# A change to a kernel

A Trainium2 kernel in Tile. Each change is traced through the code before it is run; then its result is given, and at the end why.

## The inputs

From the reference program:

~~~python
kernel_name = 'mk_gnn_preln_d1_gnn_r16_673c24'
~~~

The reference program's inputs, by name, type and shape:

~~~text
x: float32 [1024, 512]
src: int32 [16384]
dst: int32 [16384]
L0_gnn_cond: float32 [16, 256, 512]
L0_gnn_bn_w: float32 [512]
L0_gnn_bn_b: float32 [512]
L0_gnn_gcn_in_w: float32 [512, 512]
L0_gnn_gcn_in_b: float32 [512]
L0_gnn_gcn_out_w: float32 [512, 512]
L0_gnn_gcn_out_b: float32 [512]
L0_gnn_Wq: float32 [4, 512, 512]
L0_gnn_Wk: float32 [4, 512, 512]
L0_gnn_Wv: float32 [4, 512, 512]
L0_gnn_Wo: float32 [4, 512, 512]
L0_gnn_ln2_w: float32 [4, 512]
L0_gnn_ln2_b: float32 [4, 512]
L0_gnn_ln3_w: float32 [4, 512]
L0_gnn_ln3_b: float32 [4, 512]
L0_gnn_geglu_w: float32 [4, 512, 4096]
L0_gnn_geglu_b: float32 [4, 4096]
L0_gnn_ffo_w: float32 [4, 2048, 512]
L0_gnn_ffo_b: float32 [4, 512]
~~~

## The kernel

This version passes the check below. Parts that the changes do not touch are left out, as marked.

~~~python
from contextlib import ExitStack, contextmanager, nullcontext
from itertools import islice
import concourse.bass as bass
import concourse.tile as tile
from concourse import mybir
from concourse.masks import make_identity
from concourse._compat import with_exitstack
F32 = mybir.dt.float32
F16 = mybir.dt.float16
BF16 = mybir.dt.bfloat16
F32R = mybir.dt.float32r
I32 = mybir.dt.int32
# ... lines 13 to 48 left out
):
# ... lines 50 to 54 left out
    L = Wq.shape[0]
# ... lines 56 to 58 left out
    NB = N // P
    KC = D // P
# ... lines 61 to 68 left out
    slots = ctx.enter_context(tc.tile_pool(name="slots", bufs=35))
# ... lines 70 to 74 left out
    psum = ctx.enter_context(tc.tile_pool(name="psum", bufs=8, space=bass.MemoryType.PSUM))
    @contextmanager
    def waiting_for(ins, engine):
        traced = nc.cur_bb.bb.instructions
        n = len(traced)
        yield
        for i in traced[n:]:
            if i.engine == engine:
                tc.add_manual_dep(i, ins.ins.name, mybir.DependencyInfo(
                    mybir.DependencyClass.Sync, mybir.DependencyReason.DATA))
# ... lines 85 to 88 left out
        before = next((i for i in reversed(traced) if i.engine == engine), None)
# ... lines 90 to 97 left out
    def behind_traced(*engines):
        traced = nc.cur_bb.bb.instructions
        n = len(traced)
        last = {e: next(i for i in reversed(traced) if i.engine == e) for e in engines}
        yield
        for i in traced[n:]:
            if i.engine in last:
                tc.add_manual_dep(i, last[i.engine].name, mybir.DependencyInfo(
                    mybir.DependencyClass.NoSync, mybir.DependencyReason.DATA))
    def bank(name):
        return psum.tile([P, 512], F32, tag="bank", name=name)
# ... lines 109 to 111 left out
        return slots.tile([P, 2, 512], F32, tag="slot", name=name)
    def slots_of(n, name):
        return [slot(f"{name}_{i}") for i in range(n)]
    def load_w(w2d, name):
        w = slots_of(2, name)
        for i in range(2):
            load_w.last = nc.sync.dma_start(
# ... lines 119 to 131 left out
    def rsqrt(var, name, eps=0.0):
        k = var.shape[1]
        def t(n, dtype=F32):
            return small.tile([P, k], dtype, tag=f"rs_{n}{k}", name=f"{n}_{name}",
                              bufs=4 if k == 1 or n == "y" else 2)
        v = t("v")
        rsqrt.first = nc.vector.tensor_scalar(v, var, float(eps), None, OP.add)
        y = t("y")
        nc.vector.tensor_scalar(y.bitcast(I32), v.bitcast(I32), -0.5, RSQRT_SEED, OP.mult, OP.add)
        for third in (True, False):
            a, b, y2 = t("a"), t("b"), t("y")
            nc.vector.scalar_tensor_tensor(a, y, -0.5, v, OP.mult, OP.mult)
            if third:
                nc.vector.scalar_tensor_tensor(b, a, CUBIC, y, OP.mult, OP.mult)
                c = t("c")
                nc.vector.scalar_tensor_tensor(c, b, 2.5 / CUBIC, b, OP.add, OP.mult)
                nc.vector.scalar_tensor_tensor(y2, c, 1.875, y, OP.add, OP.mult)
            else:
                nc.vector.tensor_tensor(b, a, y, OP.mult)
                rsqrt.last = nc.vector.scalar_tensor_tensor(y2, b, 1.5, y, OP.add, OP.mult)
            y = y2
        return y
# ... lines 154 to 158 left out
    def deviations(mv, name):
        return rsqrt(mv.rearrange("p (n c) -> p n c", c=2)[:, :, 1], name, EPS)
# ... lines 161 to 167 left out
    def scaled(xts, mv, rstd, name, to=None):
        xns = []
        for i, xt in enumerate(xts):
            xn = to[i] if to else t512(f"xn_{name}_{i}")
            scaled.last = nc.vector.tensor_scalar(xn, xt, mv[:, 2 * i:2 * i + 1],
# ... lines 173 to 177 left out
    def transposed(t, name, each=lambda ins: ins):
        pt = bank(f"tr_{name}")
        for k in range(4):
            transposed.last = each(nc.tensor.transpose(pt[:, k * P:(k + 1) * P],
# ... lines 182 to 205 left out
    def turn_cond(g, by=(0, 1), each=lambda ins: ins):
        t = slots_of(2, f"ct_0_{g}")
        for i, ctile in enumerate(raw_conds.pop(g)):
            pt = four(transposed(ctile, f"cond_{g}_{i}", each))
            for k in range(2):
# ... lines 211 to 213 left out
                else:
                    nc.scalar.copy(to, of)
        raw_x[0, g] = t
    raw_conds, raw_x = {}, {}
# ... lines 218 to 254 left out
    def right_parts(x, name, room=None):
        parts = [slots_of(len(x), f"{n}_{name}") for n in ("bh", "bl", "bs")]
        for i, (h, l, s, x) in enumerate(zip(*parts, x)):
            nc.scalar.mul(twelve_bits(h), x, INWARD / TINY)
            for k in range(2):
# ... lines 260 to 266 left out
                else:
                    right_parts.last = nc.vector.scalar_tensor_tensor(
                        twelve_bits(s)[:, k, :], hk, -TINY, lk, OP.mult, OP.add)
        return parts
    def split_cond(g, behind=None):
        if g < NG:
            conds[g] = [[], [], []]
            for i, x in enumerate(raw_x.pop((0, g))):
                with tc.issue_after(behind.ins) if behind and i else nullcontext():
# ... lines 276 to 279 left out
    def plain(to, left, c, right, of=range(KC)):
        for k in of:
            nc.tensor.matmul(to, left[k // 2][:, k % 2, c * P:(c + 1) * P],
                             right[k // 2][:, k % 2, :], start=k == 0, stop=k == KC - 1)
    class Twelve:
# ... lines 285 to 296 left out
        def begin(self):
            self.bank = bank(self.name)
            self.multiply(0, True, False)
            self.multiply(1, False, True)
            nc.scalar.mul(self.bank, self.bank, 1.0 + TINY)
        def end(self):
# ... lines 303 to 305 left out
            else:
                nc.scalar.copy(self.to(), self.bank)
    def staggered(units, beside):
        for i, u in enumerate(units):
            u.begin()
# ... lines 311 to 332 left out
    gp = graph.enter_context(tc.tile_pool(name="graph", bufs=1))
# ... lines 334 to 341 left out
    raw_wk = load_w(Wk[0], "wk_0")
    fetch_cond(1)
    w_in = load_w(gcn_in_w, "w_in")
    raw_wv = load_w(Wv[0], "wv_0")
# ... lines 346 to 353 left out
    at = 0
# ... lines 355 to 375 left out
    first = gp.tile([P, 2], F32, name="first")
    nc.vector.scalar_tensor_tensor(first[:, 0:1], tid, float(STEP), side[:, 0:1], OP.mult,
                                   OP.subtract)
    nc.vector.scalar_tensor_tensor(first[:, 0:1], first[:, 0:1], 0.0, win[:, 1:2], OP.max, OP.min)
    nc.vector.tensor_tensor(first[:, 1:2], first[:, 0:1], win[:, 0:1], OP.add)
# ... lines 381 to 390 left out
    nc.vector.tensor_scalar(edges_f[:, 1, :], edges_f[:, 1, :], first[:, 0:1], None, OP.subtract)
# ... lines 392 to 395 left out
    nc.vector.tensor_tensor(outside[:, 0:1], ends[:, 0:1], first[:, 0:1], OP.is_lt)
    outside_last = nc.vector.tensor_tensor(outside[:, 1:2], ends[:, 1:2], first[:, 1:2], OP.is_ge)
# ... lines 398 to 407 left out
    nc.scalar.copy(edges_t, pe[:, :2 * P].rearrange("p (a b) -> p a b", a=2))
# ... lines 409 to 415 left out
    nc.scalar.copy(cols, pc[:, :n_cols])
    nc.scalar.copy(gcols, pg[:, :P])
    ids_made = nc.scalar.copy(ids, ids_f)
    (_, load_act, load_pe, load_dve, _), (unsorted,) = nc.values_load_multi_w_load_instructions(total_out, min_val=0,
                                                                   max_val=2 * P)
    with tc.issue_after(load_pe.ins), tc.issue_after(load_act.ins):
        turn_cond(0, (0, 0))
    cond_turned = transposed.last
    h0T = [slots_of(2, f"h0T{i}") for i in range(2)]
    with tc.issue_after(outside_last.ins):
        mean, root = moments(xb, "x", x_mean.rearrange("p a b -> p (a b)"))
    with tc.issue_after(numbered.ins):
        nc.gpsimd.tensor_copy(x_root, root)
    for nb, xn in enumerate(scaled(xb, mean, root, "x", xb)):
        with tc.issue_after(cond_turned.ins):
            pt = transposed(xn, f"x{nb}")
        c0 = (nb % 4) * P
        for k in range(2):
            with tc.issue_after(ids_made.ins):
# ... lines 435 to 443 left out
    brs = rsqrt(bmv[:, :, 1], "bn", EPS)
# ... lines 445 to 481 left out
    pdeg = bank("deg")
    HALF = P // 2
    def degrees(d, of, part):
# ... lines 485 to 488 left out
        degrees.last = nc.tensor.matmul(pdeg[:, d:d + 1], of_d, ones, start=True, stop=True,
                                        skip_group_check=True)
    def low_hot(t, name):
        hot = gp.tile([P, P], BF16, tag="low", name=name, bufs=5)
        nc.vector.tensor_scalar(hot, ids[:, :P], low_t[:, t:t + 1], None, OP.is_equal)
        return hot
    def low_hots(t, n):
        off = gp.tile([P, n, P], BF16, tag="off", name=f"off_{t}", bufs=2)
        for i in range(n):
            nc.scalar.activation(off[:, i, :], ids[:, :P], AF.Abs, bias=minus_low[:, t + i:t + i + 1])
        nc.scalar.activation(off, off, AF.Relu, bias=1.0, scale=-1.0)
        return [off[:, i, :] for i in range(n)]
    acc, counted, lows = {}, {}, {}
    def touched(t):
        f = first_of[t]
        return range(f // HALF, (f + win_of[t] - 1) // HALF + 1)
    def count(t):
        if t % 8 == 0:
            lows.update(zip(range(t + 4, t + 8), low_hots(t + 4, 4)))
        low = lows.pop(t) if t in lows else low_hot(t, f"lo_{t}")
        of_t = gp.tile([P, NB * WIN], BF16, tag="hot", name=f"hot_{t}", bufs=10)[:, :NB * win_of[t]]
        nc.vector.tensor_scalar(of_t, ids[:, :NB * win_of[t]], key_t[:, t:t + 1], None, OP.is_equal)
        hot = of_t.rearrange("p (s n) -> p s n", s=NB)
        for j in touched(t):
            begun = j in acc
            if not begun:
                acc[j] = bank(f"cs_{j}")
            done = t + 1 == ET or j not in touched(t + 1)
            n0, n1 = max(first_of[t], j * HALF), min(first_of[t] + win_of[t], (j + 1) * HALF)
            to = acc[j].rearrange("p (s n) -> p s n", n=HALF)
            if done:
                nc.tensor.matmul(to[:, j // 2, :], ident_16,
                                 ident_16[:, j % 2 * HALF:(j % 2 + 1) * HALF],
                                 start=False, stop=False, skip_group_check=True)
            nc.tensor.matmul(to[:, :, n0 - j * HALF:n1 - j * HALF],
                             low, hot[:, :, n0 - first_of[t]:n1 - first_of[t]],
                             start=not begun, stop=done, skip_group_check=True)
            if done:
                nc.scalar.copy(counts[j // 2][:, :, j % 2 * HALF:(j % 2 + 1) * HALF], to)
                counted[j] = t
        for j, when in list(counted.items()):
            if t - when >= 8:
                if j % 2:
                    degrees(j // 2, C[j // 2], t512(f"part_{j // 2}"))
                del counted[j]
    def count_any():
        pe = bank("edges_any")
        for i, of in enumerate((edges_f[:, 2, :], high)):
            nc.tensor.transpose(pe[:, i * P:(i + 1) * P], of, ident)
        both = hall[:, 0, :2 * ET].rearrange("p (a t) -> p a t", a=2)
        nc.vector.tensor_copy(both, pe[:, :2 * P].rearrange("p (a b) -> p a b", a=2))
        masks = by_sources(hall[:, 1:3, :])
        for s in range(NB):
            nc.vector.tensor_scalar(masks[:, s, :], both[:, 1, :], float(s), None, OP.is_equal)
        for quarter in range(4):
            of = [bank(f"ca_{quarter}_{s}") for s in range(4)]
            n0 = quarter * 2 * P
            for t in range(ET):
                low = low_hot(t, f"la_{quarter}_{t}")
                for s in range(NB):
                    hot = gp.tile([P, 2 * P], BF16, tag="hot", name=f"ha_{quarter}_{t}_{s}",
                                  bufs=10)
                    nc.vector.tensor_scalar(hot, ids[:, n0:n0 + 2 * P], both[:, 0, t:t + 1],
                                            masks[:, s, t:t + 1], OP.is_equal, OP.mult)
                    c0 = s % 2 * 2 * P
                    nc.tensor.matmul(of[s // 2][:, c0:c0 + 2 * P], low, hot,
                                     start=(t == 0 and s % 2 == 0),
                                     stop=(t == ET - 1 and s % 2 == 1), skip_group_check=True)
            for q in range(2):
                d = 2 * quarter + q
                c0 = (d % 2 * 2 + q) * P
                nc.tensor.matmul(of[d // 2][:, c0:c0 + P], ident_16, ident_16,
                                 start=False, stop=True, skip_group_check=True)
            whole = [hall[:, 3:5, :], hall[:, 5:7, :]]
            for s in range(4):
                for i in range(2):
                    for q in range(2):
                        nc.scalar.copy(by_sources(whole[q])[:, 2 * s + i, :],
                                       of[s][:, (2 * i + q) * P:(2 * i + q + 1) * P])
            for q in range(2):
                d = 2 * quarter + q
                degrees(d, whole[q], hall[:, 7, :])
# ... lines 571 to 577 stand in the diff
        nc.sync.dma_start(hall, bass.AP(tensor=gcn_in_b.tensor, offset=gcn_in_b.offset,
                                        ap=[[0, P], [0, NB], [1, D]]))
    def add_left(left, rows, to, root, name):
        for d in range(NB):
            nc.sync.dma_start(left.rearrange("p a b -> p (a b)"), left_dram[d])
            pl = bank(f"left_{name}_{d}")
            for s in range(NB):
                of = by_sources(left)[:, s, :]
                nc.vector.tensor_scalar(of, of, root[:, s:s + 1], None, OP.mult)
                nc.tensor.matmul(pl, of, rows[s], start=(s == 0), stop=(s == NB - 1))
            nc.vector.scalar_tensor_tensor(to[d], pl, root[:, d:d + 1], to[d], OP.mult, OP.add)
    begin_h()
    hs_in = rows_of("hs_in")
    steps = (step for nb in range(NB)
             for step in project_steps(nb, h0T, w_in, "in",
                                       lambda nb, ph: nc.scalar.copy(hs_in[nb], ph)))
    turn_cond(1, (0, 0))
    begun = {n: slots_of(2, f"{n}_begun") for n in ("k0", "v0", "k1")}
    def begin(n, c, left, right):
        a = bank(f"begun_{n}_{c}")
        plain(a, left, c, right)
        nc.scalar.copy(begun[n][c // 2][:, c % 2, :], a)
    with tc.issue_after(shifted_last.ins):
        for c in range(2):
            begin("k0", c, raw_wk, raw_x[0, 0])
    with ExitStack() as behind:
        for begun_by in (scaled_last, shifted_last):
            behind.enter_context(tc.issue_after(begun_by.ins))
        for t in range(ET):
            if t % (ET // (NB * KC)) == 0:
                next(steps)
            count(t)
# ... lines 610 to 628 stand in the diff
        for ds in [(0, 1), *((d,) for d in range(2, NB))]:
            pa = [bank(f"agg_{name}_{d}") for d in ds]
            for s in range(NB):
                for d, to in zip(ds, pa):
                    for i, part in enumerate(parts):
                        nc.tensor.matmul(to, counts[d][:, s, :], part[s],
                                         start=(s == 0 and i == 0),
                                         stop=(s == NB - 1 and i == 1))
            for d, to in zip(ds, pa):
                emit(d, to)
    def aggregate_turned(pa, counts, parts, sources, half, stop):
        for k in range(KC):
            for s in sources:
                for i, part in enumerate(parts):
                    nc.tensor.matmul(pa[k], part[s][:, k * P:(k + 1) * P],
                                     counts[s][:, half * 512:(half + 1) * 512],
                                     start=s == 0 and i == 0,
                                     stop=stop and s == sources[-1] and i == 1,
                                     skip_group_check=True)
            yield k
    def add_left_turned(left, rows, pas):
        for d in range(NB):
            nc.sync.dma_start(left.rearrange("p a b -> p (a b)"), left_dram[d])
            c0 = d % 4 * P
            for k in range(KC):
                for part in rows:
                    for s in range(NB):
                        nc.tensor.matmul(pas[d // 4][k][:, c0:c0 + P],
                                         part[s][:, k * P:(k + 1) * P], by_sources(left)[:, s, :],
                                         start=False, stop=False, skip_group_check=True)
    graph.close()
    parts_pool = graph.enter_context(tc.tile_pool(name="parts", bufs=NB))
    high_rows = [parts_pool.tile([P, 512], F32, tag="high", name=f"high_{nb}") for nb in range(NB)]
    parts_in = of_twelve_bits(high_rows), of_twelve_bits(rows_of("hs_low"))
    for nb in range(NB):
        own, hi = hs_in[nb], high_rows[nb]
        if nb == NB - 1:
            nc.scalar.mul(own, own, root[:, nb:nb + 1])
            nc.scalar.copy(parts_in[0][nb], own)
            last_low = nc.gpsimd.tensor_tensor(parts_in[1][nb], own, hi, OP.subtract)
        else:
            nc.scalar.mul(parts_in[0][nb], own, root[:, nb:nb + 1])
            nc.vector.scalar_tensor_tensor(parts_in[1][nb], own, root[:, nb:nb + 1], hi,
                                           OP.mult, OP.subtract)
    nc.gpsimd.tensor_copy(dinv, root)
    def into_h(d, pa):
        nc.vector.scalar_tensor_tensor(h[d], pa, root[:, d:d + 1], h[d], OP.mult, OP.add)
    def acc_tile(name):
        return accs.tile([P, 512], F32, tag="acc", name=name)
    def turn(xn, to_halves, c0, wcol, bcol, name, by=(0, 1), each=lambda ins: ins):
        pt = transposed(xn, name, each)
        for k in range(KC):
            to = to_halves[k // 2][:, k % 2, c0:c0 + P]
            of = pt[:, k * P:(k + 1) * P]
            w, b = cols[:, wcol + k:wcol + k + 1], cols[:, bcol + k:bcol + k + 1]
            if by[k % 2]:
                nc.vector.tensor_scalar(to, of, w, b, OP.mult, OP.add)
            else:
                nc.scalar.activation(to, of, AF.Identity, bias=b, scale=w)
    def scores(l, g, qT, kT):
        c0 = (g % 4) * P
        probs = {}
        banks = [bank(f"sc_{l}_{g}_{u}") for u in range(4)]
        for c2 in range(2):
            for a in range(2):
                for j in range(2):
                    pj = slice(j * DH, (j + 1) * DH)
                    for b in range(2):
                        pin(nc.tensor.matmul(
                            banks[2 * c2 + j][b * NPG:(b + 1) * NPG, a * M:(a + 1) * M],
                            qT[g // 4][c2][pj, a, c0 + b * NPG:c0 + (b + 1) * NPG],
                            kT[c2][pj, a, b * M:(b + 1) * M], start=True, stop=True))
        nmax = {}
        def largest(u):
            if u < 4:
                nmax[u] = small.tile([P, 2], F32, tag="nmax", name=f"nmax_{l}_{g}_{u}")
                nc.vector.tensor_reduce(nmax[u], banks[u].rearrange("p (a m) -> p a m", a=2),
                                        AX.X, OP.max, negate=True)
        largest(0)
        largest(1)
        for u in range(4):
# ... lines 710 to 719 left out
            for a in range(2):
                scores.last = nc.vector.tensor_scalar(pr3[:, a, :], pr3[:, a, :], inv[:, a:a + 1],
# ... lines 722 to 724 left out
    def mix(l, g, probs, v, hooks, each=pin):
# ... lines 726 to 740 left out
        for c2 in range(2):
            pTs = []
            for j in range(2):
# ... lines 744 to 748 left out
                else:
                    nc.scalar.copy(pT, pt)
# ... lines 751 to 757 left out
        mix.last = nc.scalar.mul(twelve_bits(high), po, INWARD * TINY)
        def rest():
            nc.vector.scalar_tensor_tensor(twelve_bits(low), high, -1.0 / TINY, po, OP.mult, OP.add)
            mix.last = nc.vector.tensor_tensor(twelve_bits(third), high, low, OP.subtract)
            return parts
        return rest
    def attn_out(l, g, left, right, each=lambda ins: ins):
# ... lines 765 to 776 left out
    def out_parts(l, wo):
# ... lines 778 to 785 left out
        for k in range(2):
# ... lines 787 to 789 left out
            for i in range(2):
                out_parts.last = nc.vector.scalar_tensor_tensor(
# ... lines 792 to 801 left out
    def staged(l):
# ... lines 803 to 847 left out
        for j in range(KC):
            flow = split(j, fetch(j))
            for _ in range(2 if j < PLAIN else 4):
                yield
                with behind_traced(mybir.EngineType.DVE, mybir.EngineType.Activation):
# ... lines 853 to 911 left out
    def split_left(x, h, l, s, t):
# ... lines 913 to 916 left out
        for at in range(0, x.shape[-1], 512):
            h_at, l_at, s_at = (t[:, at:min(at + 512, x.shape[-1])] for t in (h, l, s.bitcast(F32R)))
            split_left.last = pin(t.tensor_tensor(s_at, h_at, l_at, OP.subtract))
            yield split_left.last
    def columns_of(t):
        return t.rearrange("p (b k c) -> p b k c", k=2, c=P)
    class Chunk:
# ... lines 924 to 935 left out
        def sums(self):
            a, b, last = (columns_of(x) for x in self.x)
            for to, x, y, op in ((a[:, 3], a[:, 2], b[:, 1], OP.add),
                                 (a[:, 2], a[:, 0], a[:, 2], OP.subtract),
                                 (a[:, 1], a[:, 3], a[:, 0], OP.subtract),
                                 (last[:, 0], b[:, 0], a[:, 1], OP.subtract)):
                pin(nc.gpsimd.tensor_tensor(to, x, y, op))
        def split_steps(self, low, t):
            if low:
                last = three_halves(f"gs2_{self.n}")
                all_to = [[t512(f"g{n}b_{self.n}") for n in "hls"],
                          [last[:, i * M:(i + 1) * M] for i in range(3)]]
# ... lines 948 to 970 left out
        def begin(self, i):
            to = self.banks[i] = bank(f"g{i}_{self.n}")
            self.multiply(i, 0, to, True, False)
            self.multiply(i, 1, to, False, True)
            return to
        def scale(self, i):
            to = self.begin(i)
            pin(nc.scalar.mul(to, to, 1.0 + TINY))
        def scale_onto(self, i, term):
            to = self.banks.get(i)
            if to is None:
                to = self.begin(i)
# ... lines 983 to 993 left out
        def end_first(self):
            self.s1 = acc_tile(f"gs1_{self.n}")
            pin(nc.scalar.copy(self.s1, self.end(0)))
        def steps(self, sum_next, begun=False):
# ... lines 998 to 1000 left out
            if not begun:
# ... lines 1002 to 1005 left out
            if not begun:
# ... lines 1007 to 1018 left out
            if begun:
                self.begin(2)
# ... lines 1021 to 1163 left out
    def scale_first(half, root):
        blocks = range(4 * half, 4 * half + 4)
        xns.update(zip(blocks, scaled([h[nb] for nb in blocks], mv_first[half], root,
                                      f"ln2_0_{4 * half}")))
        scale_first.last = scaled.last
    def scaled_by_act(blocks, mv, root, name):
        n = len(blocks)
        less = small.tile([P, 4], F32, tag="less", name=f"less_{name}", bufs=2)[:, :n]
        scaled_by_act.last = nc.vector.scalar_tensor_tensor(less, mv.rearrange("p (n c) -> p n c", c=2)[:, :, 0], -1.0,
                                       root, OP.mult, OP.mult)
        def scale(*which):
            for i in which or range(n):
                nb = blocks[i]
                xns[nb] = t512(f"xn_{name}_{nb}")
                nc.scalar.activation(xns[nb], h[nb], AF.Identity, bias=less[:, i:i + 1],
                                     scale=root[:, i:i + 1])
# ... lines 1180 to 1191 left out
    def turn_first(l, blocks, by=((0, 1),)):
# ... lines 1193 to 1198 left out
    wk = right_parts(raw_wk, "wk_0")
    split_cond(0)
    wv = right_parts(raw_wv, "wv_0")
# ... lines 1202 to 1209 left out
        for to, of in zip(again, c_dram):
# ... lines 1211 to 1240 left out
    with tc.issue_after(load_w.last.ins):
        for d in range(NB):
            nc.sync.dma_start(c_dram[:, :, d, :].rearrange("s p n -> p s n"), by_sources(C[d]))
    again = dinv_row = w_out = raw_wv = None
    for l in range(L):
# ... lines 1246 to 1250 left out
        else:
            root = deviations(mv_first[1], "ln2_0_4")
            for i in range(2):
                wq.high(i)
                with waiting_for(rsqrt.last, mybir.EngineType.Pool):
                    wq.rest(i)
            kTs[0], vs[0], kTs[1] = (begun[n] for n in ("k0", "v0", "k1"))
            units = keys(0, 0, wk, 2) + values(0, 0, wv, 1)
        def turn_some():
            nonlocal lnT, first_rows
            if l:
                lnT = [slots_of(2, f"ln2T_{l}_{i}") for i in range(2)]
                with in_order(mybir.EngineType.DVE):
# ... lines 1264 to 1270 left out
        def split_first(i):
            first_rows.high(i)
            with in_order(mybir.EngineType.DVE):
# ... lines 1274 to 1276 left out
        def turn_more(*blocks):
            with in_order(mybir.EngineType.DVE) if l else nullcontext():
# ... lines 1279 to 1282 left out
        def finish_more(i):
            with in_order(mybir.EngineType.DVE):
                more_rows.low(i)
                more_rows.third(i)
        def split_wq(i):
            wq.high(i)
            with in_order(mybir.EngineType.DVE):
# ... lines 1290 to 1292 left out
        if l:
            with in_order(mybir.EngineType.Activation):
                first = to_scale.pop()
                staggered(units, {0: lambda: split_wq(0), 1: lambda: first(0, 1),
                                  2: lambda: first(2, 3), 3: lambda: split_wq(1), 4: turn_some,
# ... lines 1298 to 1305 left out
        else:
            with in_order(mybir.EngineType.Activation), in_order(mybir.EngineType.DVE):
                staggered(units, {2: turn_some, 3: lambda: split_first(0),
                                  4: lambda: (split_first(1), first_rows.third(0),
                                              first_rows.third(1), scale_first(1, root))})
# ... lines 1311 to 1329 left out
        def ln3_norm(*blocks, behind=None):
            with tc.issue_after(behind.ins) if behind else nullcontext():
# ... lines 1332 to 1335 left out
        def ln3_turn(nb, by=(0, 1), each=lambda ins: ins):
# ... lines 1337 to 1354 left out
        def fetch_x(nb):
            if not fetched:
                fetched["bias"] = three_halves(f"bias_out_{l}")[:, :D]
                with waiting_for(scores.last, mybir.EngineType.SP):
# ... lines 1359 to 1369 left out
        def add_bias(t, *blocks):
            if not ffb:
                with waiting_for(scores.last, mybir.EngineType.SP):
# ... lines 1373 to 1376 left out
        def scale_kept():
            root = deviations(mv_kept, f"ln3_{l}_0")
            scaled_by_act(range(4), mv_kept, root, f"ln3_{l}")()
# ... lines 1380 to 1383 left out
        for g in range(NG - 2):
# ... lines 1385 to 1391 left out
            for i, u in enumerate(k):
                u.begin()
# ... lines 1394 to 1407 left out
            oT = mix(l, g, probs, vs.pop(g), (k[-1].end, v[0].begin))
            probs = scores(l, g + 1, qT, kTs.pop(g + 1))
            with tc.issue_after(scores.last.ins):
                oT = oT()
            if g in (1, 2):
                with tc.issue_after(scores.last.ins), \
                        waiting_for(scores.last, mybir.EngineType.Activation):
                    base_of(2 * l + g - 1)
            if l == 0:
                fetch_cond(g + 3)
                split_cond(g + 2, None if g else scores.last)
            v[1].begin()
# ... lines 1420 to 1422 left out
            v[2].begin()
# ... lines 1424 to 1429 left out
            v[3].begin()
# ... lines 1431 to 1444 left out
        last = l == L - 1
# ... lines 1446 to 1460 left out
        def split_right(i, x, at=None, pool=False):
# ... lines 1462 to 1490 left out
        with in_order(mybir.EngineType.DVE):
            k = keys(l, g + 1, wk)
            k[0].begin()
# ... lines 1494 to 1497 left out
            k[1].begin()
            ln3_turn(2, (1, 1), pin)
            ln3_turn(3, (0, 0), pin)
            k[2].begin()
            k[0].end()
            ln3_norm(g - 2, g - 1)
            k[3].begin()
# ... lines 1505 to 1507 left out
            oT = mix(l, g, probs, vs.pop(g), (
                k[-1].end, lambda: split_early(0), v[0].begin,
# ... lines 1510 to 1514 left out
            v[1].begin()
            v[0].end()
            ln3_turn(g - 2, (1, 1), pin)
            v[2].begin()
            v[1].end()
            ln3_turn(g - 1, (0, 0), pin)
            v[3].begin()
# ... lines 1522 to 1529 left out
        with in_order(mybir.EngineType.DVE):
# ... lines 1531 to 1540 left out
            units[0].begin()
# ... lines 1542 to 1549 left out
            units[1].begin()
# ... lines 1551 to 1553 left out
            units[2].begin()
            units[1].end()
            units[3].begin()
# ... lines 1557 to 1562 left out
            ready[0].begin(1)
# ... lines 1564 to 1595 left out
        units[0].begin()
        ready[0].end_first()
        fill(3)
        units[1].begin()
# ... lines 1600 to 1602 left out
        units[2].begin()
        units[1].end()
        fill(1)
        units[3].begin()
# ... lines 1607 to 1613 left out
        def split_rest(short, behind=None):
            long = begin_split(0, False)
            next(long, None)
            with waiting_for(behind or split_left.low, mybir.EngineType.Pool):
# ... lines 1618 to 1622 left out
        before, short = None, iter(())
        for r in range(R):
            f = Gated(l, r) if r else f_first
            for c in range(0 if r else PLAIN, KC):
# ... lines 1627 to 1649 left out
                if the_last:
                    with in_order(mybir.EngineType.Activation), in_order(mybir.EngineType.DVE), \
                            in_order(mybir.EngineType.Pool):
                        output.split(0, nc.gpsimd, lambda: split_rest(short, left_parts.low))
                    output.fetch(1)
                for step in range(3):
# ... lines 1656 to 1661 left out
                    if step == 2 and not before:
                        with in_order(mybir.EngineType.DVE):
                            add_bias(nc.vector, NG - 2, NG - 1)
                    if step == 1 and not before:
# ... lines 1666 to 1668 left out
                        with tc.issue_after(ready[-1].loaded.ins):
# ... lines 1670 to 1682 left out
        if last:
# ... lines 1684 to 1697 left out
        else:
            half = range(4), range(4, 8)
            wk, wv = [[], [], []], [[], [], []]
            def fetch_next():
                nonlocal raw_wk
                raw_wk = load_w(Wk[l + 1], f"wk_{l + 1}")
            def fetch_values():
                nonlocal raw_wv
                raw_wv = load_w(Wv[l + 1], f"wv_{l + 1}")
# ... lines 1707 to 1715 left out
            beside = {8: lambda: (fetch_next(), take_moments(l + 1, half[0], 0, 2)),
                      9: lambda: split_of(wk, raw_wk, "wk", 0),
                      10: lambda: split_of(wk, raw_wk, "wk", 1),
# ... lines 1719 to 1721 left out
                      14: lambda: split_of(wv, raw_wv, "wv", 0)}
        with in_order(mybir.EngineType.DVE):
# ... lines 1724 to 1731 left out
            if not last:
                split_of(wv, raw_wv, "wv", 1)
# ... lines 1734 to 1757 left out
        of, at = turned[nb // 4], slice(nb % 4 * P, (nb % 4 + 1) * P)
# ... lines 1759 to 1799 left out
~~~

## The check

Each version is built for the chip and then run in the instruction-level simulator with its race detector on. The run must end, and the outputs must be finite and agree with the reference within bounds. A version can fail by a data race, a semaphore race, a deadlock, NaN or inf, wrong values, a read of memory that it has not written, or a refusal by the build. The simulator fills memory that was never written with NaN and refuses most reads of bytes that still belong to an earlier tile. Tile gives a tile its slot at its first write; tiles of one tag take their slots in the order in which the code first writes them, while other ready work may be reordered; a deadlock over slots is found when the kernel is built. The race detector takes semaphore waits and drains, with what follows from them, as order. Queue order serves between TensorE's matmuls and transposes, except in the row-tile case below; on another engine it does not order a compute instruction's write after an earlier compute instruction's read, whatever the distance. It also counts as data races, when nothing orders them, two engines on one PSUM bank and 32-partition quadrant, reads included; two matmuls from different row tiles of one tiling mode into one bank and quadrant; and two Pool instructions in which different Q7 cores both read or both write the same 16 partitions, the cores being counted from each operand's start partition. A wait on an engine's compute instruction covers its earlier compute instructions. Most reads of SBUF or PSUM bytes last written under another tensor's name are refused, padding included.

## Change 1, to the kernel above

~~~diff
--- before.py
+++ after.py
@@ -571,7 +571,7 @@
                 nc.scalar.copy(C[d].bitcast(F32R), whole[q])
                 nc.vector.tensor_tensor(whole[q], whole[q], C[d], OP.subtract)
                 nc.sync.dma_start(left_dram[d].rearrange("p (a b) -> p a b", a=2), whole[q])
-        root = rsqrt(pdeg[:, :NB], "deg_any")
+        nc.vector.tensor_copy(root, rsqrt(pdeg[:, :NB], "deg_any"))
         begin_h()
         add_left(sums, hs_in, h, root, "in")
     def begin_h():
@@ -610,19 +610,18 @@
         for _ in steps:
             pass
         first_v = bank("begun_v0")
-        plain(first_v, raw_x[0, 0], 0, raw_wv, range(2))
+        plain(first_v, raw_x[0, 0], 0, raw_wv, range(3))
         with tc.issue_after(load_dve.ins):
             for j in counted:
                 if j % 2:
                     degrees(j // 2, C[j // 2], t512(f"part_{j // 2}"))
         with tc.issue_after(degrees.last.ins):
-            plain(first_v, raw_x[0, 0], 0, raw_wv, range(2, KC))
+            plain(first_v, raw_x[0, 0], 0, raw_wv, range(3, KC))
         nc.scalar.copy(begun["v0"][0][:, 0, :], first_v)
+    root = rsqrt(pdeg[:, :NB], "deg")
     with tc.If(unsorted > 0):
         count_any()
-    root = rsqrt(pdeg[:, :NB], "deg")
-    with waiting_for(rsqrt.first, mybir.EngineType.PE):
-        begin("k1", 0, raw_wk, raw_x[0, 1])
+    begin("k1", 0, raw_wk, raw_x[0, 1])
     def of_twelve_bits(rows):
         return [t.bitcast(F32R) for t in rows]
     def aggregate(parts, name, emit):
~~~

### Trace

1. The diff by hunks.
 - Hunk 1, in `count_any`: the name `root` stops being a local. `rsqrt(pdeg[:, :NB], "deg_any")` is copied into the enclosing function's `root` (SBUF, [P, NB] F32, tag `rs_y` plus k).
 - Hunk 2a: `first_v` (one PSUM bank) takes k = 0, 1, 2 before `degrees` and k = 3 after, where the split was 2 and 2.
 - Hunk 2b: `root = rsqrt(pdeg[:, :NB], "deg")` moves ahead of `tc.If(unsorted > 0)`.
 - Hunk 2c: `begin("k1", ...)` loses its `waiting_for(rsqrt.first, PE)`.

2. Does `root` resolve inside `count_any`? The function no longer assigns it, so it is a free variable of the kernel function. At the call the latest binding is `root = rsqrt(pdeg[:, :NB], "deg")`, the line just above the `If`. The earlier `mean, root = moments(...)` value is therefore not what is overwritten.

3. Shapes of the copy. `rsqrt` takes `k = var.shape[1]`, which is NB, in both calls, and returns a [P, NB] F32 tile. `tensor_copy` on VectorE from SBUF to SBUF with equal shapes is legal, and the two tiles are distinct, so no overlap arises.

4. Slots of the y tag: `bufs=4 if k == 1 or n == "y" else 2`. The "deg" call writes y, y2, y2, the third being `root`. Could "deg_any" need `root`'s slot and wait for ever? It writes three y tiles; the first two of "deg" are dead after their last multiply. Four slots less the one held by `root` leave three, exactly what "deg_any" writes. For the two-slot tags, v is written once, a twice, b twice and c once per call, each dead within its call. No cycle forms.

5. The next y tile after "deg_any" could at worst fall on `root`'s slot. It would then wait for `root`'s readers: `add_left` in `count_any`, the scaling of `hs_in`, `dinv`, and `into_h`. The printed later calls, `deviations(mv_first[1], ...)` and `deviations(mv_kept, ...)`, serve half the blocks (four columns), so they use another tag; calls in left-out lines cannot be checked.

6. Contents of `pdeg` at the moved read. Columns are written by `degrees`, the last ones in `for j in counted: if j % 2: degrees(...)`, which stands before the new line. So on the sorted path the value is the one the old code read. On the unsorted path this first result may come from wrong counts, but `count_any` rewrites each column via `degrees(d, whole[q], ...)`, d = 2*quarter + q from 0 to 7, recomputes, and copies over all NB columns.

7. Bank hazards on `pdeg`. VectorE reads it before the `If`, and TensorE writes it again inside. These are accesses of one tile, so Tile's tracking puts a wait between them. The `start=True` matmul clears bits over its bank only; the Trainium skill's PSUM page says data stays, and each column is a single start-and-stop matmul.

8. Readers of `root`. Inside the block, `add_left(sums, hs_in, h, root, "in")` follows the copy on VectorE. After it, `nc.scalar.mul(... root[:, nb:nb + 1])`, VectorE and Pool read the same tile under the same name. If the block is skipped, the bytes come from "deg"; if taken, from the copy. The same conditional overwrite is already made for `C[d]`, by ScalarE before and inside the block, so each later reader has a writer on both paths.

9. `plain(first_v, ..., range(3))`: k = 0 starts, k = 1 and k = 2 accumulate; `range(3, KC)` gives k = 3 with KC = 4, which stops. Indices k // 2 are 0, 0, 1, 1, within the two tiles. Between them `degrees` writes the bank of `pdeg`, a different live tile, so its `start` cannot clear `first_v`'s bits. The k = 2 matmul now needs `raw_wv[1]` sooner; its load was issued long before, and waits on nothing here.

10. Does the dropped wait guard data? `begin("k1", ...)` reads `raw_wk` and `raw_x[0, 1]` and writes a fresh bank, then `begun["k1"]`. None belongs to `rsqrt`. If the fresh bank takes a used slot, the release of the former tile orders it. What is lost is only a wait of TensorE on `rsqrt.first`, which guards no data. Leaving it would have named an instruction within the conditional block; it is gone.

11. Stale `rsqrt.first` or `rsqrt.last`: after the block they name "deg_any" instructions. The printed use, `waiting_for(rsqrt.last, Pool)`, comes just after a new `deviations` call, which resets it. Uses in left-out lines cannot be checked.

12. Weighing. The riskiest new access is the conditional write of `root` ahead of readers on three engines; the in-place `tensor_copy(root, ...)` to one tracked tile closes it, with four y slots sufficing. No fault was found, and the forecast is a pass.

Verdict before the run: it passes the check (chance of passing: 83 in 100).

### Result

The version passed the check.

## Why change 1 passed

A near version deadlocked:

~~~text
DeadlockException: Deadlock detected!
Tile edges_any_1308 (needed by I-1307, BassTileConditionalBlock from kernel.py::618) is waiting for a slot of tag 'bank' of pool 'psum' (bufs=8); only 2 of that tag's slots are held (by begun_v0_1298, deg_419), but this control-flow block can't start until as many are free as its body uses.
If the tiles on a line above must be live at the same time, raise bufs= for their tag or give some of them another tag.
  line 1794, in kernel: with _tile.TileContext(nc) as tc:
~~~

From that version to this one:

~~~diff
--- before.py
+++ after.py
@@ -572,5 +572,5 @@
                 nc.vector.tensor_tensor(whole[q], whole[q], C[d], OP.subtract)
                 nc.sync.dma_start(left_dram[d].rearrange("p (a b) -> p a b", a=2), whole[q])
-        root = rsqrt(pdeg[:, :NB], "deg_any")
+        nc.vector.tensor_copy(root, rsqrt(pdeg[:, :NB], "deg_any"))
         begin_h()
         add_left(sums, hs_in, h, root, "in")
@@ -616,10 +616,11 @@
                 if j % 2:
                     degrees(j // 2, C[j // 2], t512(f"part_{j // 2}"))
+        with tc.issue_after(degrees.last.ins):
+            plain(first_v, raw_x[0, 0], 0, raw_wv, range(3, KC))
+        nc.scalar.copy(begun["v0"][0][:, 0, :], first_v)
+    root = rsqrt(pdeg[:, :NB], "deg")
     with tc.If(unsorted > 0):
         count_any()
-    root = rsqrt(pdeg[:, :NB], "deg")
-    plain(first_v, raw_x[0, 0], 0, raw_wv, range(3, KC))
     begin("k1", 0, raw_wk, raw_x[0, 1])
-    nc.scalar.copy(begun["v0"][0][:, 0, :], first_v)
     def of_twelve_bits(rows):
         return [t.bitcast(F32R) for t in rows]
~~~

The place that could most easily have broken is the PSUM bank budget at `with tc.If(unsorted > 0)`. The block allocates from the 8-slot tag `bank`: `edges_any`, four `ca_` banks per quarter, then the `left_` banks. By the message, it cannot start until as many slots are free as its body uses.

Two tiles are open just before it. `pdeg` must stay, because `degrees` inside `count_any` writes it and `rsqrt` reads it there. `first_v` need not stay. Here `plain(first_v, raw_x[0, 0], 0, raw_wv, range(3, KC))` and `nc.scalar.copy(begun["v0"][0][:, 0, :], first_v)` both stand before the `If`, so its bank is freed first and only `deg` is held.

The near version put those two lines after the block. The message lists exactly `begun_v0_1298, deg_419` as held. Six free slots were too few; seven suffice here, so the body's need is likely seven. The rule comes from the message; the near version's build stopped there, so it was never run.

`root` is also kept right: both paths leave the result in one tile, through `nc.vector.tensor_copy(root, ...)`.

On a chip. No chip run of this version is shown, and a pass in the simulator leaves that open.

The trace in hindsight. The pass was reached without the check that mattered most. Step 9 placed the k = 3 product, with its stop, after `degrees`, but used this only for `has_written` bits and did not set it against the block. No step counted the `bank` slots held when the `If` begins; step 4 counted slots for the tags of `rsqrt` alone.

The recount of step 4 holds: three y tiles per call, two a, two b, one c, one v. Steps 2, 6 and 8 decided the `root` part soundly. Step 5 rests on left-out `rsqrt` callers, and step 9's remark on the early load of `raw_wv` on the body of `load_w`, which is left out in part. The pass settles the y-tag slot doubt for the build.

To carry over. When work moves around a Tile `If` whose body allocates from a pool tag, list the tiles of that tag written before it whose last use stands in or after it, and check that the slots left are enough for the block to start (here seven were, six were not).
